# Rank-8 output correction: layout of its row factors, column factors and accumulating matmuls

A Trainium2 kernel in raw Bass, reviewed for correctness before it was run.

## The reference

~~~python
import numpy as np
import jax
import jax.numpy as jnp
def _softmax(x, axis=-1):
    return jax.nn.softmax(x, axis=axis)
def _gelu(x):
    return jax.nn.gelu(x, approximate=True)
def _silu(x):
    return jax.nn.silu(x)
def _sigmoid(x):
    return jax.nn.sigmoid(x)
def _layernorm(x, axis=-1, eps=1e-05):
    m = jnp.mean(x, axis=axis, keepdims=True)
    v = jnp.var(x, axis=axis, keepdims=True)
    return (x - m) / jnp.sqrt(v + eps)
def _scatter_add(tgt, idx, src, axis=0):
    return tgt.at[idx].add(src)
def _segment_sum(src, seg, n):
    return jax.ops.segment_sum(src, seg, n)
kernel_name = 'mk_lm_tower_d1_tok_ids4096_r4_e9ab71'
def setup_inputs(seed: int=0):
    np.random.seed(seed)
    _w = jnp.asarray
    def _rec_inputs():
        import jax
        import jax.numpy as jnp
        _rk = jax.random.key(seed)
        x = jax.random.randint(jax.random.fold_in(_rk, 1), (16, 1024), 0, 1024, jnp.int32)
        return x
    x = _rec_inputs()
    def _L0_tok_setup():
        import jax, jax.numpy as jnp
        import numpy as np
        BLOCK_SIZE = 16
        VOCAB = 1024
        N_EMBD = 64
        N_EMBD2 = 64
        B, T = (32, 256)
        def _shifted_indices(idx):
            shifts = []
            cur = idx
            for _ in range(BLOCK_SIZE):
                shifts.append(cur)
                cur = jnp.roll(cur, 1, axis=1).at[:, 0].set(VOCAB)
            return jnp.stack(shifts, 0)
        key = jax.random.key(seed)
        k1, k2, k3, k4 = jax.random.split(key, 4)
        idx = jax.random.randint(k1, (B, T), 0, VOCAB)
        wte = jax.random.normal(k2, (VOCAB + 1, N_EMBD), jnp.float32) * 0.02
        fan1 = BLOCK_SIZE * N_EMBD
        w1 = jax.random.normal(k3, (fan1, N_EMBD2), jnp.float32) / np.sqrt(fan1).astype(np.float32)
        b1 = jnp.zeros((N_EMBD2,), jnp.float32)
        w2 = jax.random.normal(k4, (N_EMBD2, VOCAB), jnp.float32) / np.sqrt(N_EMBD2).astype(np.float32)
        b2 = jnp.zeros((VOCAB,), jnp.float32)
        return {'idx': idx, 'wte': wte, 'w1': w1, 'b1': b1, 'w2': w2, 'b2': b2}
    _L0_tok_all = _L0_tok_setup()
    _L0_tok_in = {k: v for k, v in _L0_tok_all.items() if k in ('wte', 'w1', 'b1', 'w2', 'b2')}
    del _L0_tok_all
    def _L0_attn_setup():
        import jax, jax.numpy as jnp
        import numpy as np
        import math
        FACTOR = 1
        key = jax.random.key(seed)
        x = jax.random.normal(key, (8, 128, 1024), dtype=jnp.float32)
        return {'x': x}
    _L0_attn_all = _L0_attn_setup()
    _L0_attn_in = {k: v for k, v in _L0_attn_all.items() if k in ()}
    del _L0_attn_all
    def _L0_ffn_setup():
        import jax, jax.numpy as jnp
        import numpy as np
        key = jax.random.key(seed)
        k = jax.random.split(key, 6)
        x = jax.random.normal(k[0], (4, 512, 1024), jnp.float32)
        W = jax.random.normal(k[1], (1024, 1024), jnp.float32) * 0.02
        bias = jax.random.normal(k[2], (1024,), jnp.float32) * 0.02
        A = jax.random.normal(k[3], (16, 16, 1024), jnp.float32) * 0.02
        Bf = jax.random.normal(k[4], (16, 1024, 16), jnp.float32) * 0.02
        coeffs = jax.random.uniform(k[5], (16,), jnp.float32)
        scales = jnp.full((16,), 0.5, jnp.float32)
        return {'x': x, 'W': W, 'bias': bias, 'A': A, 'Bf': Bf, 'coeffs': coeffs, 'scales': scales}
    _L0_ffn_all = _L0_ffn_setup()
    _L0_ffn_in = {k: v for k, v in _L0_ffn_all.items() if k in ('W', 'bias', 'A', 'Bf', 'coeffs', 'scales')}
    del _L0_ffn_all
    return {'x': x, 'L0_tok_wte': _L0_tok_in['wte'], 'L0_tok_w1': _L0_tok_in['w1'], 'L0_tok_b1': _L0_tok_in['b1'], 'L0_tok_w2': _L0_tok_in['w2'], 'L0_tok_b2': _L0_tok_in['b2'], 'L0_ffn_W': _L0_ffn_in['W'], 'L0_ffn_bias': _L0_ffn_in['bias'], 'L0_ffn_A': _L0_ffn_in['A'], 'L0_ffn_Bf': _L0_ffn_in['Bf'], 'L0_ffn_coeffs': _L0_ffn_in['coeffs'], 'L0_ffn_scales': _L0_ffn_in['scales']}
def reference(x, L0_tok_wte, L0_tok_w1, L0_tok_b1, L0_tok_w2, L0_tok_b2, L0_ffn_W, L0_ffn_bias, L0_ffn_A, L0_ffn_Bf, L0_ffn_coeffs, L0_ffn_scales):
    import jax
    import jax.numpy as jnp
    def _L0_tok_ref(idx, wte, w1, b1, w2, b2):
        import jax, jax.numpy as jnp
        import numpy as np
        BLOCK_SIZE = 16
        VOCAB = 1024
        N_EMBD = 64
        N_EMBD2 = 64
        B, T = (32, 256)
        def _shifted_indices(idx):
            shifts = []
            cur = idx
            for _ in range(BLOCK_SIZE):
                shifts.append(cur)
                cur = jnp.roll(cur, 1, axis=1).at[:, 0].set(VOCAB)
            return jnp.stack(shifts, 0)
        sh = _shifted_indices(idx)
        emb = wte[sh]
        bsz, t = idx.shape
        x = jnp.transpose(emb, (1, 2, 0, 3)).reshape(bsz, t, BLOCK_SIZE * N_EMBD)
        h = jnp.tanh(x @ w1 + b1)
        logits = h @ w2 + b2
        return logits
    def _L0_attn_ref(x):
        import jax, jax.numpy as jnp
        import numpy as np
        import math
        FACTOR = 1
        B, C, L = x.shape
        xh = x[:, None]
        f = jnp.fft.rfft(xh, axis=-1)
        corr = jnp.fft.irfft(f * jnp.conj(f), n=L, axis=-1)
        top_k = int(FACTOR * math.log(L))
        weights, delay = jax.lax.top_k(corr, top_k)
        tmp_corr = jax.nn.softmax(weights, axis=-1)
        init_index = jnp.arange(L)
        idx = (init_index[None, None, None, None, :] + delay[..., None]) % L
        pattern = jnp.take_along_axis(xh[:, :, :, None, :], idx, axis=-1)
        delays_agg = jnp.sum(pattern * tmp_corr[..., None], axis=-2)
        return delays_agg[:, 0]
    def _L0_ffn_ref(x, W, bias, A, Bf, coeffs, scales):
        import jax, jax.numpy as jnp
        import numpy as np
        out = jnp.einsum('bsd,od->bso', x, W) + bias
        xa = jnp.einsum('bsd,erd->ebsr', x, A)
        w = coeffs * scales
        upd = jnp.einsum('ebsr,eor,e->bso', xa, Bf, w)
        return out + upd
    h = _L0_tok_ref(x, L0_tok_wte, L0_tok_w1, L0_tok_b1, L0_tok_w2, L0_tok_b2)
    h = h + _L0_attn_ref(_layernorm(h, axis=-1))
    h = h + _L0_ffn_ref(_layernorm(h, axis=-1), L0_ffn_W, L0_ffn_bias, L0_ffn_A, L0_ffn_Bf, L0_ffn_coeffs, L0_ffn_scales)
    return h
_drawn_inputs = setup_inputs
def setup_inputs(seed=0):
    import zlib
    import numpy as np
    out = dict(_drawn_inputs(seed))
    spreads = {'L0_tok_b1': (0.0, 0.1), 'L0_tok_b2': (0.0, 0.1), 'L0_ffn_scales': (0.5, 0.2)}
    factors = {'L0_ffn_bias': 3.63}
    for name, (base, spread) in spreads.items():
        noise = np.random.default_rng([zlib.crc32(name.encode()), seed]).standard_normal(out[name].shape)
        drawn = base * np.exp(spread * noise) if base else spread * noise
        out[name] = jnp.asarray(drawn.astype(out[name].dtype))
    for name, factor in factors.items():
        out[name] = (out[name] * factor).astype(out[name].dtype)
    return out
~~~

## The kernel before

This version passed the check below.

Parts that the change does not touch are left out, as marked.

~~~python
import numpy as np
import concourse.bass as bass
from concourse import mybir
from concourse.alu_op_type import AluOpType as ALU
from contextlib import ExitStack
F32 = mybir.dt.float32
F32R = mybir.dt.float32r
I32 = mybir.dt.int32
U32 = mybir.dt.uint32
ACT = mybir.ActivationFunctionType
AX = mybir.AxisListType
P = 128
NSEQ, T, L = 16, 1024, 1024
E = 64
J = 16
VOCAB = 1024
NT = T // P
NE, R = 16, 16
ER = NE * R
KC = L // P
HALF = T // 2
EPS = 1e-5
GAP = 112.0
TOPK = 6
PAD = J
SPAN = PAD + T
XW = 32
NX = 8
# ... lines 29 to 35 left out
def tower_kernel(nc, ids, wte, w1, b1, w2, b2, wT, bias, aT, bfT, coeffs, scales,
                 ident, dft, idft, acf, lags, out, force_general=False):
    ctx = ExitStack()
    with ctx:
        def sb(name, shape, dt=F32):
            return ctx.enter_context(nc.sbuf_tensor(name, shape, dt))
        def ps(name, shape):
            return ctx.enter_context(nc.psum_tensor(name, shape, F32))
        def sem(name):
            return ctx.enter_context(nc.semaphore(name))
        xbar_twice = nc.dram_tensor("xbar_twice", (2 * L,), F32, kind="Internal").ap()
        ids_sb = sb("ids_sb", [P, NSEQ * NT], I32)
        ident_sb = sb("ident_sb", [P, P])
        shift_hi = sb("shift_hi", [P, J, E], F32R)
        shift_lo = sb("shift_lo", [P, J // 2, E], F32R)
        b1_col = sb("b1_col", [P, 1])
        hbar = sb("hbar", [E + 1, P])
        w2c = sb("w2c", [E + 1, L])
        w2mean = sb("w2mean", [E + 1, 1])
        moments = sb("moments", [E + 1, E + 3])
        moments_two = sb("moments_two", [P, 2 * (E + 3)])
        last_moments = sb("last_moments", [P, 3])
        w_hi = sb("w_hi", [P, L], F32R)
        w_lo = sb("w_lo", [P, L], F32R)
        extra = [sb(f"extra{i}", [P, L], F32R) for i in range(4)]
        aT_sb = sb("aT_sb", [P, KC, ER])
        bfT_sb = sb("bfT_sb", [P, 2, L])
        bias_row = sb("bias_row", [1, L])
        er_w = sb("er_w", [P, 2])
        h_all = sb("h_all", [P, NSEQ * NT * E])
        idx_now = [sb(f"idx_now{p}", [P, NT], I32) for p in range(2)]
        gathered = [sb(f"gathered{p}", [P, 2 * NT, E]) for p in range(2)]
        et_hl = [sb(f"et_hl{p}", [P, SPAN], F32R) for p in range(2)]
        et_hh = [sb(f"et_hh{p}", [P, SPAN + 8], F32R) for p in range(2)]
        hT = [sb(f"hT{p}", [P, T]) for p in range(2)]
        u_hi = [sb(f"u_hi{p}", [P, T], F32R) for p in range(2)]
        u_lo = [sb(f"u_lo{p}", [P, T], F32R) for p in range(2)]
        xT = [sb(f"xT{p}", [P, 2 * P], F32R) for p in range(2)]
        a_sb = [sb(f"a_sb{p}", [P, NT]) for p in range(2)]
        mean_sb = [sb(f"mean_sb{p}", [P, NT]) for p in range(2)]
        u_rows = sb("u_rows", [P, NT * (2 * E + 1)])
        h_row = u_rows[:, 0:NT * (E + 1)].rearrange("p (i n) -> p i n", i=NT)
        bh_row = u_rows[:, NT * (E + 1):].rearrange("p (i e) -> p i e", i=NT)
        odd = sb("odd", [P, T + 1])
        x_row = sb("x_row", [P, NT, XW], F32R)
        prod = sb("prod", [P, NT, E + 1])
        quad = sb("quad", [P, NT])
        var = sb("var", [P, NT])
        lin = sb("lin", [P, NT])
        cert = sb("cert", [P, NT])
        cert_max = sb("cert_max", [P, NT])
        var_eps = sb("var_eps", [P, NT])
        inv_std = sb("inv_std", [P, NT])
        a_sq = sb("a_sq", [P, NT])
        var2 = sb("var2", [P, NT])
        var2_eps = sb("var2_eps", [P, NT])
        beta = sb("beta", [P, NT])
        inv_a = sb("inv_a", [P, NT])
        minus_half = sb("minus_half", [P, NT])
        obuf = sb("obuf", [P, 4, 2, L])
# ... lines 96 to 128 left out
        def y_view(hh):
            return (mix_ps, sum_ps)[hh][:, 0:4 * (E + 3)].rearrange("p (j two n) -> p j two n", j=2, two=2)
        def in_pairs(rows):
            if len(rows.shape) == 2:
                return rows.rearrange("p (two j) -> p j two", two=2)
# ... lines 134 to 149 left out
        ones_set = sem("ones_set")
        blocks_zeroed = sem("blocks_zeroed")
        blocks_set = sem("blocks_set")
        hbar_set = sem("hbar_set")
        mom_done = sem("mom_done")
        mom_kept = sem("mom_kept")
        xbar_step = sem("xbar_step")
        xbar_stored = sem("xbar_stored")
        xa_done = sem("xa_done")
        xa_kept = sem("xa_kept")
        g_done = sem("g_done")
        w_hi_set = sem("w_hi_set")
        extra_zeroed = sem("extra_zeroed")
        w_set = sem("w_set")
        g_hi_set = sem("g_hi_set")
        row0_in, rows_in = sem("row0_in"), sem("rows_in")
        acf_done = sem("acf_done")
        acf_kept = sem("acf_kept")
        idx_ready = sem("idx_ready")
        rows_gathered = [sem(f"rows_gathered{p}") for p in range(2)]
        et_done = sem("et_done")
        et_hi_kept = sem("et_hi_kept")
        et_lo_kept = sem("et_lo_kept")
        et_top_kept = sem("et_top_kept")
        et_back_kept = sem("et_back_kept")
# ... lines 175 to 211 left out
        FIRST = 4
        def in_step(k, g, u):
            return isinstance(g, int) and 2 * g + u == k
        def steps(eng, step, after_step0, after_step1):
# ... lines 216 to 228 left out
        def _(sp):
            sp.dma_start(ids_sb[:, :], ids).then_inc(ids_in, 16)
            sp.dma_start(w2c[0:E, :], w2).then_inc(w2_in, 16)
            sp.dma_start(w2c[E:E + 1, :], b2).then_inc(w2_in, 16)
            sp.dma_start(ident_sb[:, :], ident).then_inc(consts_in, 16)
            for half in range(2):
                sp.dma_start(b1_col[E * half:E * half + E, :], b1).then_inc(b1_in, 16)
# ... lines 236 to 244 left out
                for c in range(half * KC // 2, (half + 1) * KC // 2, 2):
                    sp.dma_start(wT_sb[:, c:c + 2, :], wT[P * c:P * (c + 2), :].rearrange("(c p) n -> p c n", p=P)).then_inc(wT_in[c // 2], 16)
            load_wT(0)
            sp.wait_ge(mom_kept, 5)
            for n in range(2):
                sp.dma_start(xbar_twice[L * n:L * (n + 1)].rearrange("(c p) -> c p", p=P), xbar_rows.bitcast(F32)).then_inc(xbar_stored, 16)
            sp.wait_ge(xbar_stored, 32)
            for n in range(2):
                width = L - P * n
                sp.dma_start(extra[n][:, 0:width].bitcast(F32), bass.AP(xbar_twice.tensor, 512 * n + 1, [[1, P], [1, width]])).then_inc(hankel_in, 16)
            load_wT(1)
            sp.dma_start(bfT_sb[:, :, :], bfT.rearrange("(c p) n -> p c n", p=P)).then_inc(bfT_in, 16)
            sp.wait_ge(extra_zeroed, 1)
            sp.wait_ge(w_set, 3)
            for n, row in ((0, b_hi), (1, b_lo), (5, bias_hi), (6, bias_lo), (7, bias_hi)):
                sp.dma_start(extra[0][n:n + 1, :].bitcast(F32), row.bitcast(F32)).then_inc(row0_in, 16)
            sp.wait_ge(w_set, 4)
            for n, row in ((2, g_hi), (3, g_lo), (4, g_hi)):
                sp.dma_start(extra[0][n:n + 1, :].bitcast(F32), row.bitcast(F32)).then_inc(row0_in, 16)
            sp.wait_ge(row0_in, 16 * NX)
            for i in range(1, 4):
                sp.dma_start(extra[i][XW * i:XW * i + NX, :].bitcast(F32), extra[0][0:NX, :].bitcast(F32)).then_inc(rows_in, 16)
            def step(g, u, front, mid, back):
                if back:
                    c = 2 * (g - 1) + u
                    last = not front and not mid
                    for q in range(3 if last else 4):
                        sp.wait_ge(oa_kept, NT * c + 2 * q + 2)
                        sp.wait_ge(ov_kept, NT * c + 2 * q + 2)
                        sp.dma_start(out_pairs[bass.ds(4 * c + q, 1)].rearrange("a p i o -> (a p) i o"),
                                     obuf[:, q, :, :]).then_inc(stored[q], 16)
                    if last:
                        sp.wait_ge(oa_kept, NT * c + 7)
                        sp.wait_ge(ov_kept, NT * c + 7)
# ... lines 279 to 289 left out
            with sp.If(need != 0):
                with sp.Fori(0, NSEQ * NT) as t:
                    for n, (src, used, count) in enumerate((
# ... lines 293 to 295 left out
                        dst, rows = (table[:, 0, :], src) if n == 2 else (table, src.rearrange("(c p) n -> p c n", p=P))
                        sp.dma_start(dst, rows).then_inc(g_table_in, 16)
                        wait_alone(sp, g_table_in, 96 * t + 16 * n + 16, sp_passed)
                    sp.wait_ge(g_dve, 10 * t + 10)
# ... lines 300 to 302 left out
        def _(pool):
            def gather(s, p, uses):
                ge(pool, et_done, uses)
                pool.tensor_copy(idx_now[p][:, :], ids_sb[:, bass.ds(NT * s, NT)]).then_inc(idx_ready, 1)
                wait_alone(pool, idx_ready, s + 1, pool_passed)
            def gather_rows(p, i):
                pool.indirect_dma_start(
                    gathered[p][:, i, :], None, wte,
                    bass.IndirectOffsetOnAxis(ap=idx_now[p][:, i:i + 1].bitcast(U32), axis=0),
                ).then_inc(rows_gathered[p], 16)
            pool.wait_ge(ids_in, 16)
            gather(0, 0, 0)
            for i in range(NT):
                gather_rows(0, i)
            pool.memset(x_row[:, :, :].bitcast(F32), 0.0)
            pool.memset(minus_half[:, :], -0.5)
            pool.memset(g_ones[:, :], 1.0)
            pool.memset(cert_max[:, :], -3.0e38)
            pool.memset(h_row[:, :, E:E + 1], 2.0).then_inc(zeros_set, 1)
            pool.wait_ge(zeros_set, 1)
            pool.memset(x_row[:, :, 0:2].bitcast(F32), 1.0).then_inc(zeros_set, 1)
            def step(g, u, front, mid, back, last=False):
                a, b = 2 * g + u, 2 * g + u - 1
                more = front and not last
                if more:
                    gather(a + 1, 1 - u, a)
                    for i in range(NT // 2):
                        gather_rows(1 - u, i)
                if in_step(1, g, u):
                    pool.wait_ge(acf_done, 1)
                    for i in range(4):
                        last_fill = pool.memset(extra[i][:, :].bitcast(F32), 0.0)
                    last_fill.then_inc(extra_zeroed, 1)
                if mid:
                    pb = 1 - u
                    wait_alone(pool, var_ready, b + 1, pool_passed)
                    pool.tensor_scalar(var_eps[:, :], var[:, :], EPS, None, ALU.add).then_inc(scal_step, 1)
                    wait_alone(pool, scal_step, 7 * b + 1, pool_passed)
                    pool.tensor_tensor(inv_std[:, :], var_eps[:, :], minus_half[:, :], ALU.pow).then_inc(scal_step, 1)
                    wait_alone(pool, scal_step, 7 * b + 2, pool_passed)
                    pool.tensor_scalar(a_sb[pb][:, :], inv_std[:, :], 1.0, None, ALU.add).then_inc(scal_step, 1)
                    wait_alone(pool, scal_step, 7 * b + 3, pool_passed)
                    pool.tensor_tensor(a_sq[:, :], a_sb[pb][:, :], a_sb[pb][:, :], ALU.mult).then_inc(scal_step, 1)
                    wait_alone(pool, scal_step, 7 * b + 4, pool_passed)
                    pool.tensor_tensor(var2[:, :], a_sq[:, :], var[:, :], ALU.mult).then_inc(scal_step, 1)
                    wait_alone(pool, scal_step, 7 * b + 5, pool_passed)
                    pool.tensor_scalar(var2_eps[:, :], var2[:, :], EPS, None, ALU.add).then_inc(scal_step, 1)
                    wait_alone(pool, scal_step, 7 * b + 6, pool_passed)
                    pool.tensor_tensor(beta[:, :], var2_eps[:, :], minus_half[:, :], ALU.pow).then_inc(scal_step, 1)
                    if in_step(1, g, u):
                        pool.wait_ge(g_done, 1)
# ... lines 354 to 377 left out
        def _(act):
            act.wait_ge(b1_in, 32)
            nc.scalar.activation(hbar[0:E, :], b1_col[0:E, 0:1].to_broadcast([E, P]), ACT.Tanh).then_inc(hbar_set, 1)
            act.wait_ge(w2T_done, 1)
            for n, bank in enumerate((sum_ps, mix_ps)):
                nc.scalar.copy(w2cT[:, 4 * n:4 * n + 4, :],
                               bank[:, 0:4 * (E + 1)].rearrange("p (c n) -> p c n", c=4)).then_inc(w2T_kept, 1)
            act.wait_ge(w1_in, 32)
            nc.scalar.copy(shift_hi[:, :, :], w1_ld).then_inc(shift_hi_set, 1)
            def tile_out(c, pc, i):
                q = i // 2
# ... lines 389 to 393 left out
            def step(g, u, front, mid, back):
                a, b, c = 2 * g + u, 2 * g + u - 1, 2 * (g - 1) + u
                pb = 1 - u
                def keep_et_hi():
                    act.wait_ge(et_done, a + 1)
                    for odd_tiles in range(2):
                        nc.scalar.copy(tiles_of(et_hl[u][0:E, PAD:SPAN], odd_tiles),
                                       pair_bank(et_ps, odd_tiles)).then_inc(et_hi_kept, 1)
                def keep_et_back():
                    act.wait_ge(et_hi_kept, 2 * a + 2)
                    nc.scalar.copy(et_hh[u][E:P, PAD + 8:PAD + 8 + T], et_hl[u][0:E, PAD:SPAN].bitcast(F32)).then_inc(et_back_kept, 1)
                def keep_odd(hh):
                    act.wait_ge(conv_done, 2 * a + hh + 1)
                    ge(act, shifts_added, 2 * a + hh)
                    n = HALF - hh
                    nc.scalar.copy(odd[0:E, HALF * hh + 1:HALF * hh + 1 + n], conv_ps[E:P, 0:n]).then_inc(odd_kept, 1)
                def take_tanh(hh):
                    act.wait_ge(shifts_added, 2 * a + hh + 1)
                    rows = slice(E * hh, E * (hh + 1))
                    nc.scalar.activation(hT[u][rows, 0:HALF], hT[u][rows, 0:HALF], ACT.Tanh,
                                         bias=b1_col[rows, 0:1]).then_inc(tanh_done, 1)
                if back:
                    tile_out(c, u, 0)
# ... lines 417 to 427 left out
                if in_step(0, g, u):
                    act.wait_ge(pad_conv_done, 1)
                    nc.scalar.copy(odd[0:E, 0:1], conv_ps[E:P, 0:1]).then_inc(pad_conv_kept, 1)
                if back:
                    tile_out(c, u, 2)
                    tile_out(c, u, 3)
                if mid:
                    act.wait_ge(tanh_done, 2 * b + 2)
                    nc.scalar.copy(u_hi[pb][0:E, 0:HALF], hT[pb][0:E, 0:HALF])
                    nc.scalar.copy(hT[pb][E:P, HALF:T].bitcast(F32R), hT[pb][E:P, 0:HALF])
                    nc.scalar.copy(u_hi[pb][0:E, HALF:T], hT[pb][E:P, 0:HALF]).then_inc(h_hi_kept, 1)
                if in_step(1, g, u):
                    act.wait_ge(g_done, 1)
                    nc.scalar.copy(g_hi, o_ps[E:E + 1, 0:2, :].rearrange("p a n -> p (a n)")).then_inc(g_hi_set, 1)
                if front:
                    keep_odd(0)
                if back:
                    tile_out(c, u, 4)
                if front:
                    take_tanh(0)
                if back:
                    tile_out(c, u, 5)
                if back and not front:
                    tile_out(c, u, 6)
                if mid:
                    act.wait_ge(ut_done, b + 1)
                    for odd_tiles in range(2):
                        nc.scalar.copy(tiles_of(u_hi[pb][E:P, :], odd_tiles), pair_bank(sum_ps, odd_tiles)).then_inc(hi_kept, 1)
                    act.wait_ge(xt_done, b + 1)
                    nc.scalar.copy(xT[pb][:, :], et_ps[:, 0:2 * P]).then_inc(xt_kept, 1)
                if front:
                    keep_odd(1)
                if front:
                    take_tanh(1)
                if back and front:
                    tile_out(c, u, 6)
                if back:
                    tile_out(c, u, 7)
            steps(act, step, lambda: None, lambda: None)
            act.wait_ge(flag_set, 1)
            need = act.value_load(flag[0:1, 0:1], min_val=0, max_val=1)
            with act.If(need != 0):
                with act.Fori(0, NSEQ * NT) as t:
                    act.wait_ge(g_pe, 11 * t + 1)
                    nc.scalar.copy(g_hT[0:E + 1, 0:P], mix_ps[0:E + 1, 0:P]).then_inc(g_act, 1)
                    act.wait_ge(g_pe, 11 * t + 3)
                    nc.scalar.copy(hT[1][:, :], o_ps[:, 2:4, :].rearrange("p a n -> p (a n)")).then_inc(g_act, 1)
                    act.wait_ge(g_pe, 11 * t + 4)
                    spec = gathered[0][:, :, :].rearrange("p i n -> p (i n)")
# ... lines 477 to 482 left out
                    act.wait_ge(g_pe, 11 * t + 6)
                    nc.scalar.copy(hT[1][:, :], o_ps[:, 2:4, :].rearrange("p a n -> p (a n)")).then_inc(g_act, 1)
                    act.wait_ge(g_pe, 11 * t + 7)
                    nc.scalar.copy(gathered[1][:, :, :].rearrange("p i n -> p (i n)"),
                                   o_ps[:, 0:2, :].rearrange("p a n -> p (a n)")).then_inc(g_act, 1)
                    act.wait_ge(g_pe, 11 * t + 9)
                    nc.scalar.copy(hT[1][:, :], o_ps[:, 2:4, :].rearrange("p a n -> p (a n)")).then_inc(g_act, 1)
        @block.vector
        def _(dve):
# ... lines 492 to 497 left out
            dve.wait_ge(w2_mean, 1)
            nc.vector.tensor_scalar(w2c[:, :], w2c[:, :], w2mean[:, 0:1], None, ALU.subtract).then_inc(w2_centred, 1)
            dve.wait_ge(pad_in, 16)
            for p in range(2):
                nc.vector.tensor_copy(et_hh[p][0:E, 0:PAD], pad_col[:, 0:1].to_broadcast([E, PAD]))
                nc.vector.tensor_copy(et_hh[p][E:P, 0:PAD + 8], pad_col[:, 0:1].to_broadcast([E, PAD + 8]))
                nc.vector.tensor_copy(et_hl[p][0:E, 0:PAD], pad_col[:, 0:1].to_broadcast([E, PAD])).then_inc(pads_hi, 1)
            dve.wait_ge(pads_hi, 2)
            for p in range(2):
                nc.vector.tensor_tensor(et_hl[p][E:P, 0:PAD], pad_col[:, 0:1].to_broadcast([E, PAD]),
                                        et_hl[p][0:E, 0:PAD].bitcast(F32), ALU.subtract).then_inc(pads_set, 1)
            dve.wait_ge(mom_done, 1)
            nc.vector.tensor_copy(moments[:, E + 1:E + 2], w2mean[:, :])
# ... lines 511 to 515 left out
            for half in range(2):
                rows, js = slice(E * half, E * half + E), slice(J // 2 * half, J // 2 * (half + 1))
                nc.vector.tensor_tensor(shift_lo[rows, :, :], w1_ld[rows, js, :], shift_hi[rows, js, :].bitcast(F32),
                                        ALU.subtract).then_inc(shift_set, 1)
            dve.wait_ge(mom_done, 3)
            nc.vector.tensor_copy(last_moments[:, :], o_ps[:, 2, 1:4])
# ... lines 522 to 550 left out
            def least_gap():
                dve.wait_ge(acf_done, 1)
                nc.vector.reduce_max(verdict[0:1, 1:2], o_ps[0:1, 2, :], AX.X).then_inc(acf_kept, 1)
                dve.wait_ge(acf_kept, 1)
                nc.vector.scalar_tensor_tensor(verdict[0:1, 2:3], o_ps[0:1, 3, 0:1], 1.0 - 1.0 / 512, verdict[0:1, 1:2],
                                               ALU.mult, ALU.subtract).then_inc(acf_kept, 1)
            def weight_halves():
                nc.vector.tensor_copy(b_hi, w2c[E:E + 1, :])
                nc.vector.tensor_copy(w_hi[0:E, :], w2c[0:E, :]).then_inc(w_hi_set, 1)
                dve.wait_ge(w_hi_set, 1)
                nc.vector.tensor_tensor(w_lo[0:E, :], w2c[0:E, :], w_hi[0:E, :].bitcast(F32), ALU.subtract).then_inc(w_set, 1)
                nc.vector.tensor_tensor(b_lo, w2c[E:E + 1, :], b_hi.bitcast(F32), ALU.subtract).then_inc(w_set, 1)
                nc.vector.tensor_copy(bias_hi, bias_row[:, :]).then_inc(w_hi_set, 1)
                dve.wait_ge(w_hi_set, 2)
                nc.vector.tensor_tensor(bias_lo, bias_row[:, :], bias_hi.bitcast(F32), ALU.subtract).then_inc(w_set, 1)
            gw = o_ps[0:E, 0:2, :].rearrange("p a n -> p (a n)")
            gb = o_ps[E:E + 1, 0:2, :].rearrange("p a n -> p (a n)")
            def g_hi_halves():
                dve.wait_ge(g_done, 1)
                nc.vector.tensor_copy(w_hi[E:P, :], gw).then_inc(w_hi_set, 1)
                dve.wait_ge(g_hi_set, 1)
                nc.vector.tensor_tensor(g_lo, gb, g_hi.bitcast(F32), ALU.subtract).then_inc(w_set, 1)
            def g_lo_half():
                dve.wait_ge(w_hi_set, 3)
                nc.vector.tensor_tensor(w_lo[E:P, :], gw, w_hi[E:P, :].bitcast(F32), ALU.subtract).then_inc(w_set, 1)
            def give_verdict():
                dve.wait_ge(v_pool, 1)
# ... lines 578 to 587 left out
            def step(g, u, front, mid, back):
# ... lines 589 to 593 left out
                def keep_et_lo():
                    for odd_tiles in range(2):
                        dve.wait_ge(et_hi_kept, 2 * a + odd_tiles + 1)
                        hi, lo = (tiles_of(et_hl[u][r:r + E, PAD:SPAN], odd_tiles) for r in (0, E))
                        nc.vector.tensor_tensor(lo, pair_bank(et_ps, odd_tiles), hi.bitcast(F32), ALU.subtract).then_inc(et_lo_kept, 1)
                def keep_et_top():
                    dve.wait_ge(et_hi_kept, 2 * a + 2)
                    nc.vector.tensor_copy(et_hh[u][0:E, PAD:SPAN], et_hl[u][0:E, PAD:SPAN].bitcast(F32)).then_inc(et_top_kept, 1)
                def add_shifts(hh):
                    dve.wait_ge(odd_kept, 2 * a + hh + 1)
                    cols = slice(HALF * hh, HALF * (hh + 1))
                    nc.vector.tensor_tensor(hT[u][E * hh:E * hh + E, 0:HALF], conv_ps[0:E, :], odd[0:E, cols],
                                            ALU.add).then_inc(shifts_added, 1)
                def variance(hh):
                    dve.wait_ge(h_ready, b + 1)
                    dve.wait_ge(y_done, 2 * b + hh + 1)
                    y, pairs = y_view(hh), slice(2 * hh, 2 * hh + 2)
                    products = prod[:, 4 * hh:4 * hh + 4, :].rearrange("p (j two) n -> p j two n", two=2)
                    nc.vector.tensor_tensor(products, y[:, :, :, 0:E + 1], in_pairs(h_row)[:, pairs], ALU.mult).then_inc(prod_ready, 1)
                    nc.vector.tensor_scalar(in_pairs(mean_sb[pb][:, :])[:, pairs], y[:, :, :, E + 1], last_moments[:, 1:2],
                                            None, ALU.add)
                    nc.vector.tensor_scalar(in_pairs(lin[:, :])[:, pairs], y[:, :, :, E + 2], last_moments[:, 2:3], None, ALU.add)
                    dve.wait_ge(prod_ready, 2 * b + hh + 1)
                    nc.vector.tensor_reduce(in_pairs(quad[:, :])[:, pairs], products, AX.X, ALU.add).then_inc(quad_ready, 1)
                def scale_h():
                    dve.wait_ge(scal_step, 7 * b + 7)
                    nc.vector.tensor_tensor(bh_row, h_row[:, :, 0:E],
                                            beta[:, :].unsqueeze(2).to_broadcast([P, NT, E]), ALU.mult).then_inc(u_ready, 1)
                    nc.vector.reciprocal(inv_a[:, :], a_sb[pb][:, :]).then_inc(x_step, 1)
                    nc.vector.tensor_copy(x_row[:, :, 2:4], beta[:, :].unsqueeze(2).to_broadcast([P, NT, 2])).then_inc(x_step, 1)
                    dve.wait_ge(x_step, 3 * b + 1)
                    nc.vector.tensor_copy(x_row[:, :, 5:7], inv_a[:, :].unsqueeze(2).to_broadcast([P, NT, 2])).then_inc(x_step, 1)
                    dve.wait_ge(x_step, 3 * b + 2)
                    nc.vector.tensor_tensor(x_row[:, :, 4], beta[:, :], x_row[:, :, 2].bitcast(F32), ALU.subtract)
                    dve.wait_ge(x_step, 3 * b + 3)
                    nc.vector.tensor_tensor(x_row[:, :, 7], inv_a[:, :], x_row[:, :, 5].bitcast(F32),
                                            ALU.subtract).then_inc(x_ready, 1)
                if back:
                    tile_out(c, u, 0)
                if mid and not in_step(1, g, u):
                    variance(0)
                if front:
                    keep_et_lo()
                if back:
                    tile_out(c, u, 1)
                if mid and in_step(1, g, u):
                    variance(0)
                if mid:
# ... lines 642 to 660 left out
                if mid:
                    dve.wait_ge(h_hi_kept, b + 1)
                    nc.vector.tensor_tensor(u_lo[pb][0:E, 0:HALF], hT[pb][0:E, 0:HALF], u_hi[pb][0:E, 0:HALF].bitcast(F32), ALU.subtract)
                    nc.vector.tensor_tensor(u_lo[pb][0:E, HALF:T], hT[pb][E:P, 0:HALF], hT[pb][E:P, HALF:T],
                                            ALU.subtract).then_inc(h_lo_kept, 1)
                if in_step(1, g, u):
                    least_gap()
# ... lines 668 to 684 left out
                if mid:
                    for odd_tiles in range(2):
                        dve.wait_ge(hi_kept, 2 * b + odd_tiles + 1)
                        nc.vector.tensor_tensor(tiles_of(u_lo[pb][E:P, :], odd_tiles), pair_bank(sum_ps, odd_tiles),
                                                tiles_of(u_hi[pb][E:P, :], odd_tiles).bitcast(F32), ALU.subtract).then_inc(lo_kept, 1)
                if in_step(0, g, u):
                    keep_xa()
# ... lines 692 to 706 left out
            with dve.If(need != 0):
# ... lines 708 to 712 left out
                LINKS = 26
                with dve.Fori(0, NSEQ * NT) as t:
                    count = [0]
                    def link(ins):
                        count[0] += 1
                        ins.then_inc(g_link, 1)
                        wait_alone(dve, g_link, LINKS * t + count[0], dve_passed)
                    def variance_eps(src, col):
                        for n in range(2):
                            last = nc.vector.bn_stats(g_stats[:, 6 * n:6 * n + 6], src[:, 512 * n:512 * (n + 1)])
                        link(last)
                        link(nc.vector.bn_aggr(g_mv[:, :], g_stats[:, :]))
                        nc.vector.tensor_scalar(g_row[:, col:col + 1], g_mv[:, 1:2], EPS, None, ALU.add).then_inc(g_dve, 1)
                    link(nc.vector.tensor_copy(prod[:, 0, 0:E], h_all[:, bass.ds(E * t, E)]))
                    nc.vector.memset(prod[:, 0, E:E + 1], 1.0).then_inc(g_dve, 1)
# ... lines 728 to 731 left out
                    dve.wait_ge(g_pool, 2 * t + 1)
                    nc.vector.tensor_scalar(ab0, left, g_mv[:, 0:1], g_row[:, 1:2], ALU.subtract, ALU.mult).then_inc(g_dve, 1)
                    dve.wait_ge(g_pe, 11 * t + 5)
                    link(nc.vector.tensor_copy(ab0, right))
# ... lines 736 to 766 left out
                    dve.wait_ge(g_pool, 2 * t + 2)
                    nc.vector.tensor_scalar(ab0, rows, g_mv[:, 0:1], g_row[:, 5:6], ALU.subtract, ALU.mult).then_inc(g_dve, 1)
                    dve.wait_ge(g_pe, 11 * t + 10)
                    for n in range(2):
# ... lines 771 to 773 left out
                    dve.wait_ge(g_pe, 11 * t + 11)
                    nc.vector.tensor_tensor(g_hT[:, :], rows, left, ALU.add).then_inc(g_dve, 1)
                    dve.wait_ge(g_stored, 16 * t + 16)
                    assert count[0] == LINKS, count
        @block.tensor
        def _(pe):
# ... lines 780 to 792 left out
            pe.wait_ge(ones_set, 1)
            mm(o_ps[0:E + 1, 1, 0:1], moments[:, 0:E + 1], hbar[:, 0:1], start=True, stop=True).then_inc(mom_done, 1)
            pe.wait_ge(mom_kept, 2)
            mm(o_ps[:, 2, 0:1], hbar[:, :], moments[:, E + 2:E + 3], start=True, stop=True)
            mm(o_ps[:, 2, 1:4], hbar[E:E + 1, :], moments[E:E + 1, E:E + 3], start=True, stop=True).then_inc(mom_done, 1)
            def conv(u, col, width):
                for m in range(J // 2):
                    mm(conv_ps[:, 0:width], shift_hi[:, 2 * m:2 * m + 2, :], et_hl[u][:, col - 2 * m:col - 2 * m + width],
# ... lines 801 to 804 left out
                return last
            tr(o_ps[:, 3, 0:E + 1], hbar[:, :], ident_sb[0:E + 1, 0:E + 1]).then_inc(mom_done, 1)
            def padding_conv():
                pe.wait_ge(shift_set, 2)
                pe.wait_ge(pads_set, 2)
                conv(0, J - 2, 2).then_inc(pad_conv_done, 1)
            def xbar_by_rows():
                pe.wait_ge(mom_kept, 4)
                tr(o_ps[0:KC, 0, 0:P], xbar_col[:, :], ident_sb[:, :]).then_inc(mom_done, 1)
            def xa_product():
                pe.wait_ge(aT_in, 16)
# ... lines 816 to 831 left out
            def xbar_correlation():
# ... lines 833 to 836 left out
                for c in range(KC):
                    last = mm(o_ps[0:1, 3, 0:1], xbar_col[:, c:c + 1], xbar_col[:, c:c + 1], start=(c == 0), stop=(c == KC - 1))
                last.then_inc(acf_done, 1)
            def step(g, u, front, mid, back):
                a, b, c = 2 * g + u, 2 * g + u - 1, 2 * (g - 1) + u
                pb = 1 - u
                def tile_product(i):
                    if i == 0:
                        pe.wait_ge(h_hi_kept, c + 1)
                        pe.wait_ge(h_lo_kept, c + 1)
                        pe.wait_ge(hi_kept, 2 * c + 2)
                        pe.wait_ge(lo_kept, 2 * c + 2)
                        pe.wait_ge(xt_kept, c + 1)
                    if i == 1 and in_step(2, g, u):
                        pe.wait_ge(rows_in, 48)
                    ge(pe, oa_kept, NT * c + i - 1)
                    ge(pe, ov_kept, NT * c + i - 1)
                    cols = slice(P * i, P * (i + 1))
                    factors = ((u_hi[u][:, cols], w_hi), (u_lo[u][:, cols], w_hi), (u_hi[u][:, cols], w_lo),
                               (xT[u][:, P * (i // 4):P * (i // 4 + 1)], extra[i % 4]))
                    for n in range(2):
                        for f, (lhsT, rhs) in enumerate(factors):
                            last = mm(o_ps[:, 2 * (i % 2) + n, :], lhsT, rhs[:, 512 * n:512 * (n + 1)],
                                      start=(f == 0), stop=(f == len(factors) - 1))
                    last.then_inc(o_done, 1)
                def transpose_rows():
                    pe.wait_ge(rows_gathered[u], 16 * NT * (g + 1))
                    ge(pe, et_lo_kept, 2 * a)
                    ge(pe, xt_kept, a - 1)
                    for j in range(NT // 2):
                        last = tr(et_ps[:, P * j:P * (j + 1)],
                                  gathered[u][:, 2 * j:2 * j + 2, :].rearrange("p i e -> p (i e)"), ident_sb[:, :])
                    last.then_inc(et_done, 1)
                def transpose_h():
                    ge(pe, hi_kept, 2 * b)
                    ge(pe, lo_kept, 2 * b)
# ... lines 873 to 925 left out
                if back:
                    tile_product(4)
                    tile_product(5)
                if back and not front:
                    tile_product(6)
                if mid:
                    pe.wait_ge(u_ready, b + 1)
                    for j in range(NT // 2):
                        last = tr(sum_ps[:, P * j:P * (j + 1)], bh_row[:, 2 * j:2 * j + 2, :].rearrange("p i e -> p (i e)"),
                                  ident_sb[:, :])
                    last.then_inc(ut_done, 1)
                    pe.wait_ge(x_ready, b + 1)
                    ge(pe, et_lo_kept, 2 * (a + front))
                    for hh in range(2):
                        last = tr(et_ps[:, P * hh:P * (hh + 1)],
                                  x_row[:, 4 * hh:4 * hh + 4, :].bitcast(F32).rearrange("p i x -> p (i x)"), ident_sb[:, :])
                    last.then_inc(xt_done, 1)
                if front:
                    conv_half(1)
                if back and front:
                    tile_product(6)
                if back:
                    tile_product(7)
            def after_step0():
                pe.wait_ge(xa_kept, 2)
                for n in range(2):
                    last = tr(mix_ps[:, (E + 1) * n:(E + 1) * (n + 1)], xa_sb[:, P * n:P * (n + 1)], ident_sb[0:E + 1, 0:E + 1])
                last.then_inc(xa_done, 1)
            def after_step1():
                pe.wait_ge(w_set, 5)
                pe.wait_ge(acf_kept, 2)
                pe.wait_ge(row0_in, 16 * NX)
            pe.wait_ge(blocks_set, 2)
            steps(pe, step, after_step0, after_step1)
            pe.wait_ge(flag_set, 1)
            need = pe.value_load(flag[0:1, 0:1], min_val=0, max_val=1)
            with pe.If(need != 0):
# ... lines 963 to 982 left out
                with pe.Fori(0, NSEQ * NT) as t:
                    pe.wait_ge(g_dve, 10 * t + 1)
                    tr(mix_ps[0:E + 1, 0:P], prod[:, 0, :], ident_sb[:, :]).then_inc(g_pe, 1)
                    pe.wait_ge(g_act, 7 * t + 1)
                    for n in range(2):
                        mm(left[:, 512 * n:512 * (n + 1)], g_hT[0:E + 1, 0:P], w2c[:, 512 * n:512 * (n + 1)], start=True, stop=True)
                    mm(sum_ps[:, 0:1], g_hT[0:E + 1, 0:P], w2mean[:, :], start=True, stop=True).then_inc(g_pe, 1)
                    pe.wait_ge(g_dve, 10 * t + 3)
                    transpose_all()
# ... lines 992 to 1023 left out
def kernel(**inputs):
# ... lines 1025 to 1037 left out
    arrays = {
# ... lines 1039 to 1049 left out
        "lags": np.tile(np.arange(L, dtype=np.float32), (P, 1)),
# ... lines 1051 to 1053 left out
    args = {n: nc.dram_tensor(f"in_{n}", v.shape, mybir.dt.from_np(v.dtype), kind="ExternalInput").ap()
            for n, v in arrays.items()}
    out = nc.dram_tensor("out", (NSEQ, T, L), F32, kind="ExternalOutput").ap()
# ... lines 1057 to 1060 left out
~~~

## The change

The last term of each output tile has only eight meaningful contraction rows, yet it ran as a full 128-row matmul against four mostly zero `extra` buffers. The new version keeps one copy of the eight rows in each 32-partition strip of `extra[0]`, and writes two copies of the per-row factors into `x_row`. Each output bank then takes its correction from its own strip with an eight-row matmul. This drops two `extra` buffers, the zero fill on GpSimd and its semaphore.

~~~diff
--- before.py
+++ after.py
@@ -56,9 +56,9 @@
         moments_two = sb("moments_two", [P, 2 * (E + 3)])
         last_moments = sb("last_moments", [P, 3])
         w_hi = sb("w_hi", [P, L], F32R)
         w_lo = sb("w_lo", [P, L], F32R)
-        extra = [sb(f"extra{i}", [P, L], F32R) for i in range(4)]
+        extra = [sb(f"extra{i}", [P, L], F32R) for i in range(2)]
         aT_sb = sb("aT_sb", [P, KC, ER])
         bfT_sb = sb("bfT_sb", [P, 2, L])
         bias_row = sb("bias_row", [1, L])
         er_w = sb("er_w", [P, 2])
@@ -69,16 +69,16 @@
         et_hh = [sb(f"et_hh{p}", [P, SPAN + 8], F32R) for p in range(2)]
         hT = [sb(f"hT{p}", [P, T]) for p in range(2)]
         u_hi = [sb(f"u_hi{p}", [P, T], F32R) for p in range(2)]
         u_lo = [sb(f"u_lo{p}", [P, T], F32R) for p in range(2)]
-        xT = [sb(f"xT{p}", [P, 2 * P], F32R) for p in range(2)]
+        xT = [sb(f"xT{p}", [P, NT // 2 * P], F32R) for p in range(2)]
         a_sb = [sb(f"a_sb{p}", [P, NT]) for p in range(2)]
         mean_sb = [sb(f"mean_sb{p}", [P, NT]) for p in range(2)]
         u_rows = sb("u_rows", [P, NT * (2 * E + 1)])
         h_row = u_rows[:, 0:NT * (E + 1)].rearrange("p (i n) -> p i n", i=NT)
         bh_row = u_rows[:, NT * (E + 1):].rearrange("p (i e) -> p i e", i=NT)
         odd = sb("odd", [P, T + 1])
-        x_row = sb("x_row", [P, NT, XW], F32R)
+        x_row = sb("x_row", [P, NT, 2, XW], F32R)
         prod = sb("prod", [P, NT, E + 1])
         quad = sb("quad", [P, NT])
         var = sb("var", [P, NT])
         lin = sb("lin", [P, NT])
@@ -158,9 +158,8 @@
         xa_done = sem("xa_done")
         xa_kept = sem("xa_kept")
         g_done = sem("g_done")
         w_hi_set = sem("w_hi_set")
-        extra_zeroed = sem("extra_zeroed")
         w_set = sem("w_set")
         g_hi_set = sem("g_hi_set")
         row0_in, rows_in = sem("row0_in"), sem("rows_in")
         acf_done = sem("acf_done")
@@ -253,18 +252,18 @@
                 width = L - P * n
                 sp.dma_start(extra[n][:, 0:width].bitcast(F32), bass.AP(xbar_twice.tensor, 512 * n + 1, [[1, P], [1, width]])).then_inc(hankel_in, 16)
             load_wT(1)
             sp.dma_start(bfT_sb[:, :, :], bfT.rearrange("(c p) n -> p c n", p=P)).then_inc(bfT_in, 16)
-            sp.wait_ge(extra_zeroed, 1)
+            sp.wait_ge(acf_done, 1)
             sp.wait_ge(w_set, 3)
             for n, row in ((0, b_hi), (1, b_lo), (5, bias_hi), (6, bias_lo), (7, bias_hi)):
                 sp.dma_start(extra[0][n:n + 1, :].bitcast(F32), row.bitcast(F32)).then_inc(row0_in, 16)
             sp.wait_ge(w_set, 4)
             for n, row in ((2, g_hi), (3, g_lo), (4, g_hi)):
                 sp.dma_start(extra[0][n:n + 1, :].bitcast(F32), row.bitcast(F32)).then_inc(row0_in, 16)
             sp.wait_ge(row0_in, 16 * NX)
             for i in range(1, 4):
-                sp.dma_start(extra[i][XW * i:XW * i + NX, :].bitcast(F32), extra[0][0:NX, :].bitcast(F32)).then_inc(rows_in, 16)
+                sp.dma_start(extra[0][XW * i:XW * i + NX, :].bitcast(F32), extra[0][0:NX, :].bitcast(F32)).then_inc(rows_in, 16)
             def step(g, u, front, mid, back):
                 if back:
                     c = 2 * (g - 1) + u
                     last = not front and not mid
@@ -313,27 +312,22 @@
             pool.wait_ge(ids_in, 16)
             gather(0, 0, 0)
             for i in range(NT):
                 gather_rows(0, i)
-            pool.memset(x_row[:, :, :].bitcast(F32), 0.0)
+            pool.memset(x_row[:, :, :, :].bitcast(F32), 0.0)
             pool.memset(minus_half[:, :], -0.5)
             pool.memset(g_ones[:, :], 1.0)
             pool.memset(cert_max[:, :], -3.0e38)
             pool.memset(h_row[:, :, E:E + 1], 2.0).then_inc(zeros_set, 1)
             pool.wait_ge(zeros_set, 1)
-            pool.memset(x_row[:, :, 0:2].bitcast(F32), 1.0).then_inc(zeros_set, 1)
+            pool.memset(x_row[:, :, :, 0:2].bitcast(F32), 1.0).then_inc(zeros_set, 1)
             def step(g, u, front, mid, back, last=False):
                 a, b = 2 * g + u, 2 * g + u - 1
                 more = front and not last
                 if more:
                     gather(a + 1, 1 - u, a)
                     for i in range(NT // 2):
                         gather_rows(1 - u, i)
-                if in_step(1, g, u):
-                    pool.wait_ge(acf_done, 1)
-                    for i in range(4):
-                        last_fill = pool.memset(extra[i][:, :].bitcast(F32), 0.0)
-                    last_fill.then_inc(extra_zeroed, 1)
                 if mid:
                     pb = 1 - u
                     wait_alone(pool, var_ready, b + 1, pool_passed)
                     pool.tensor_scalar(var_eps[:, :], var[:, :], EPS, None, ALU.add).then_inc(scal_step, 1)
@@ -453,9 +447,9 @@
                     act.wait_ge(ut_done, b + 1)
                     for odd_tiles in range(2):
                         nc.scalar.copy(tiles_of(u_hi[pb][E:P, :], odd_tiles), pair_bank(sum_ps, odd_tiles)).then_inc(hi_kept, 1)
                     act.wait_ge(xt_done, b + 1)
-                    nc.scalar.copy(xT[pb][:, :], et_ps[:, 0:2 * P]).then_inc(xt_kept, 1)
+                    nc.scalar.copy(xT[pb][:, :], et_ps[:, :]).then_inc(xt_kept, 1)
                 if front:
                     keep_odd(1)
                 if front:
                     take_tanh(1)
@@ -614,20 +608,22 @@
                                             None, ALU.add)
                     nc.vector.tensor_scalar(in_pairs(lin[:, :])[:, pairs], y[:, :, :, E + 2], last_moments[:, 2:3], None, ALU.add)
                     dve.wait_ge(prod_ready, 2 * b + hh + 1)
                     nc.vector.tensor_reduce(in_pairs(quad[:, :])[:, pairs], products, AX.X, ALU.add).then_inc(quad_ready, 1)
+                def both(col):
+                    return col[:, :].unsqueeze(2).to_broadcast([P, NT, 2])
                 def scale_h():
                     dve.wait_ge(scal_step, 7 * b + 7)
                     nc.vector.tensor_tensor(bh_row, h_row[:, :, 0:E],
                                             beta[:, :].unsqueeze(2).to_broadcast([P, NT, E]), ALU.mult).then_inc(u_ready, 1)
                     nc.vector.reciprocal(inv_a[:, :], a_sb[pb][:, :]).then_inc(x_step, 1)
-                    nc.vector.tensor_copy(x_row[:, :, 2:4], beta[:, :].unsqueeze(2).to_broadcast([P, NT, 2])).then_inc(x_step, 1)
+                    nc.vector.tensor_copy(x_row[:, :, :, 2:4], both(beta).unsqueeze(3).to_broadcast([P, NT, 2, 2])).then_inc(x_step, 1)
                     dve.wait_ge(x_step, 3 * b + 1)
-                    nc.vector.tensor_copy(x_row[:, :, 5:7], inv_a[:, :].unsqueeze(2).to_broadcast([P, NT, 2])).then_inc(x_step, 1)
+                    nc.vector.tensor_copy(x_row[:, :, :, 5:7], both(inv_a).unsqueeze(3).to_broadcast([P, NT, 2, 2])).then_inc(x_step, 1)
                     dve.wait_ge(x_step, 3 * b + 2)
-                    nc.vector.tensor_tensor(x_row[:, :, 4], beta[:, :], x_row[:, :, 2].bitcast(F32), ALU.subtract)
+                    nc.vector.tensor_tensor(x_row[:, :, :, 4], both(beta), x_row[:, :, :, 2].bitcast(F32), ALU.subtract)
                     dve.wait_ge(x_step, 3 * b + 3)
-                    nc.vector.tensor_tensor(x_row[:, :, 7], inv_a[:, :], x_row[:, :, 5].bitcast(F32),
+                    nc.vector.tensor_tensor(x_row[:, :, :, 7], both(inv_a), x_row[:, :, :, 5].bitcast(F32),
                                             ALU.subtract).then_inc(x_ready, 1)
                 if back:
                     tile_out(c, u, 0)
                 if mid and not in_step(1, g, u):
@@ -846,19 +842,22 @@
                         pe.wait_ge(h_lo_kept, c + 1)
                         pe.wait_ge(hi_kept, 2 * c + 2)
                         pe.wait_ge(lo_kept, 2 * c + 2)
                         pe.wait_ge(xt_kept, c + 1)
-                    if i == 1 and in_step(2, g, u):
-                        pe.wait_ge(rows_in, 48)
                     ge(pe, oa_kept, NT * c + i - 1)
                     ge(pe, ov_kept, NT * c + i - 1)
                     cols = slice(P * i, P * (i + 1))
-                    factors = ((u_hi[u][:, cols], w_hi), (u_lo[u][:, cols], w_hi), (u_hi[u][:, cols], w_lo),
-                               (xT[u][:, P * (i // 4):P * (i // 4 + 1)], extra[i % 4]))
+                    factors = ((u_hi[u][:, cols], w_hi), (u_lo[u][:, cols], w_hi), (u_hi[u][:, cols], w_lo))
                     for n in range(2):
                         for f, (lhsT, rhs) in enumerate(factors):
-                            last = mm(o_ps[:, 2 * (i % 2) + n, :], lhsT, rhs[:, 512 * n:512 * (n + 1)],
-                                      start=(f == 0), stop=(f == len(factors) - 1))
+                            mm(o_ps[:, 2 * (i % 2) + n, :], lhsT, rhs[:, 512 * n:512 * (n + 1)], start=(f == 0), stop=False)
+                    if i == 0 and in_step(2, g, u):
+                        pe.wait_ge(rows_in, 48)
+                    for n in range(2):
+                        k = 2 * (i % 2) + n
+                        rows = slice(XW * k, XW * k + NX)
+                        last = mm(o_ps[:, k, :], xT[u][rows, P * (i // 2):P * (i // 2 + 1)],
+                                  extra[0][rows, 512 * n:512 * (n + 1)], start=False, stop=True)
                     last.then_inc(o_done, 1)
                 def transpose_rows():
                     pe.wait_ge(rows_gathered[u], 16 * NT * (g + 1))
                     ge(pe, et_lo_kept, 2 * a)
@@ -935,11 +934,11 @@
                                   ident_sb[:, :])
                     last.then_inc(ut_done, 1)
                     pe.wait_ge(x_ready, b + 1)
                     ge(pe, et_lo_kept, 2 * (a + front))
-                    for hh in range(2):
-                        last = tr(et_ps[:, P * hh:P * (hh + 1)],
-                                  x_row[:, 4 * hh:4 * hh + 4, :].bitcast(F32).rearrange("p i x -> p (i x)"), ident_sb[:, :])
+                    for q in range(NT // 2):
+                        last = tr(et_ps[:, P * q:P * (q + 1)],
+                                  x_row[:, 2 * q:2 * q + 2, :, :].bitcast(F32).rearrange("p i d x -> p (i d x)"), ident_sb[:, :])
                     last.then_inc(xt_done, 1)
                 if front:
                     conv_half(1)
                 if back and front:
~~~

## The check

The check is the build for the chip, then a run in the instruction-level simulator with its race detector on. The run must end, and the outputs must be finite and agree with the reference within bounds. The ways it can end:

A. it passes
B. a data race: two accesses to the same memory (SBUF, PSUM or DRAM) that nothing orders, a PSUM bank conflict among them
C. a semaphore race: a wait that different increments can meet, or an increment or clear that is not ordered with a wait and can change what the wait sees
D. deadlock or hang: instructions wait on each other for ever, whether the build finds the cycle, the simulator stops, or the run times out
E. NaN or inf turns up in an output or on the way
F. wrong values: finite, but they differ from the reference by more than the check allows
G. a read of memory that was never written or still holds another tile's data, or an access out of bounds
H. the build refuses the kernel: no space, an operand or instruction that the hardware rules do not allow, or a check of the builder such as low-precision accumulation
I. the chip stops the program with an error

## The review, before the run

**Strip placement (least trusted).** The new matmul uses `rows = slice(XW * k, XW * k + NX)` with k = 0..3, so operands start at partitions 0, 32, 64 and 96.
- Both operands start at the same partition and K = 8 fits a 32-row strip. The Trainium skill's TensorE page lists 0/32/64/96 as row-tile positions.
- The visible kernel already has a K = 1 matmul at partition 64 (`hbar[E:E + 1, :]`), but none at 32 or 96 and no visible float32r matmul on a partial strip. The `mm` helper is hidden, so a builder rule is the main residual risk.

**Layout.** `"p i d x -> p (i d x)"` over tiles 2q and 2q+1 puts tile i, copy d, factor x on partition 64·(i%2) + 32·d + x, in column block q.
- The reader takes k = 2·(i%2) + n and block `i // 2`, which is the same place with d = n.
- For i = 5, n = 1 this gives k = 3, partitions 96..103 and columns 256..383. Transpose q = 2 writes exactly those.
- Factor order (1, 1, β hi, β hi, β lo, 1/a hi, 1/a hi, 1/a lo) still matches rows b_hi, b_lo, g_hi, g_lo, g_hi, bias_hi, bias_lo, bias_hi.

**`extra[0]` reuse.** SP now waits `acf_done` directly. That increment sits on the last correlation matmul, the event that previously released the Pool fill.
- The hankel DMA writes precede those matmuls through `hankel_in`, so the write-after-write is ordered transitively.
- Row DMAs post 8 × 16 = 128 on `row0_in`, and SP waits `16 * NX` = 128 before replicating.
- The three copies read partitions 0..7 and write 32..39, 64..71 and 96..103, all disjoint. They post 48 on `rows_in`.
- The PE wait for 48 moved from tile 1 to tile 0, which is needed because tile 0 now uses strips 0 and 1. It stands before the first correction matmul.

**Uninitialised data.** Without the fill, other rows of `extra[0]` keep hankel values, but only the eight copied rows per strip are read. All of `x_row` is zeroed, so the 128-column transposes read written data.

**PSUM groups.** Each bank gets `start` at f = 0, two more accumulations, then the correction with `stop=True`.
- The n = 0 and n = 1 groups are open together in different banks, so neither clears the other's written bits.
- Strip k writes only bank k, so different strips never write one bank.
- `o_done` is on the n = 1 correction, last in PE order, so both banks are complete. The `oa_kept`/`ov_kept` guards for bank reuse are unchanged.

**`et_ps` and `xT`.** `transpose_rows` already fills four 128-column blocks, so 512 columns exist. Four x transposes fill the whole bank before `xt_done`, and `xT` is [128, 512], so `et_ps[:, :]` matches if the hidden declaration is one bank.
- Writes wait `et_lo_kept`. The next row transposes wait `xt_kept`.
- `xT[pb]` is rewritten only after `xt_done`, which PE posts after the previous step's tile 7, the last reader of that parity.

**`x_row` writes.** `both(beta)` is [128, 8, 2], and `unsqueeze(3)` broadcasts it to [128, 8, 2, 2], three free dimensions like `products`. `x_step` still gets three increments per trip (waits 3b+1..3b+3). The next trip's overwrite stays ordered behind the transposes by `tile_out` waiting on later PE work.

**Semaphores and progress.** The shown users of `extra_zeroed` are both removed. `acf_done` has a single increment. SP's wait depends on a subset of its former chain, and PE's wait in step 2 needs only copies that depend on work from steps 0 and 1. No cycle appears.

**Numerics.** The dropped products were against zero rows. Order and precision of the rest are unchanged.

**Space.** `extra` frees 8 KiB per partition. `xT` adds 2 KiB and `x_row` adds 1 KiB. A hidden alias of `extra[2]` or `extra[3]` would break construction, but none is visible.

Chances: A 0.81, B 0.04, C 0.01, D 0.01, E 0.01, F 0.03, G 0.01, H 0.07, I 0.01.

Forecast: A

## The result

The version passed the check. It also gave the right result on a Trainium2 chip.

## Which parts matter

Each of these was run through the same check:

- the change without its part at lines 266 to 317 (from `sp.dma_start(extra[i][XW * i:XW * i + NX, :].bitcast(F32), extra[0][0:`) of the kernel before: was refused by the build ("IndexError: list index out of range /   line 1056, in kernel: tower_kernel(nc, out=out, **args) /   line 227, in tower_kernel: @block.sync")
- the change without its part at lines 850 to 941 (from `if i == 1 and in_step(2, g, u):`) of the kernel before: was refused by the build ("ValueError: Input dims and shape must have the same length. input_dims = [["p"], ["i"], ["x"]], input_shape = [128, 4, 2, 32] /   line 774, in tower_kernel: @block.tensor /   line 955, in _: steps(pe, step, after_step0, after_step1)")

## Why

The version holds because writer, reader and index moved together at each place the change touches. The run passed with the race detector on.

**Factor placement.** The transposes use `"p i d x -> p (i d x)"` over tiles 2q and 2q+1. Factor x of tile i, copy d, lands on partition 64·(i%2) + 32·d + x, in column block i // 2. The matmul reads `rows = slice(XW * k, XW * k + NX)` with `k = 2 * (i % 2) + n`, and `P * (i // 2)`.
- For i = 3, n = 0 that is k = 2, partitions 64 to 71, columns 128 to 255. Transpose q = 1 put tile 3, copy 0 there.
- Keeping the old `i // 4` would have paired tile 2 with tile 0's factors, giving finite wrong values (not run).

**Leftover data in `extra[0]`.** The zero fill is gone, so most rows keep Hankel data.
- It does no harm because the right operand is `extra[0][rows, 512 * n:512 * (n + 1)]`, eight rows per strip.
- All eight are written: rows 0 to 7 by eight DMAs, and the other three strips by copies of them.
- A contraction over a whole 32-row strip would have met Hankel rows against the zeroed part of `x_row`. Their product is zero while that data is finite, so the exact slice matters less for the values than for not depending on that (not run).

**Overwriting the Hankel rows.** SP now has `sp.wait_ge(acf_done, 1)`. PE posts that on the last product of `xbar_correlation`, after its earlier reads in program order. The old fill waited on the same event. Without this wait, the first row DMAs would rest on `w_set` at 3. In the lines shown, the three subtractions behind that count wait only on `w_hi_set`, and where `weight_halves` stands against the wait on `acf_done` in `least_gap` is left out. A race with the correlation is therefore possible but not established (not run).

**Strip copies before use.** Tile 0 uses k = 0 and 1, so it already needs the copy at partitions 32 to 39. The wait moved to `if i == 0 and in_step(2, g, u):` with `pe.wait_ge(rows_in, 48)`, ahead of the corrections. Three copies of 16 make exactly 48. Left at i = 1, tile 0 would have read strip 1 with nothing shown that orders it after its DMA (not run).

**PSUM.** Each bank is opened by f = 0 and closed by its own correction with `start=False, stop=True`. Two groups are open at once, but in different banks. `o_done` sits on the n = 1 correction, the last matmul of the tile, so both banks are complete when it counts.

**`et_ps` and `xT`.** The x transposes now cover all four blocks.
- They wait for `et_lo_kept`, so the embedding transposes have been read out of `et_ps`.
- The next row transposes wait `ge(pe, xt_kept, a - 1)`, so the copy into `xT` has been made.
- `xT` grew to `NT // 2 * P` = 512 columns.

**What the runs with a part left out show.** Putting back the DMA part ended in "IndexError: list index out of range" in the sync block, since `extra[2]` no longer exists. Putting back the tensor part ended in a ValueError, because the three-name pattern met `input_shape = [128, 4, 2, 32]`. Both show that the parts must change together, and neither reached a simulation.

**Not settled.** No run isolates the moved `rows_in` wait, the `acf_done` wait or the strip index. Some links, such as PE's wait on `hankel_in`, its reads of the Hankel rows and the body of `tile_out`, are in lines left out. Whether the new form is faster is not shown.

## On a chip

The chip run is reported as giving the right result, so that point is closed for the run made. The Trainium skill's page on PSUM says that two row tiles writing one bank and quadrant together can raise an error or give silently wrong sums; by the code, strip k writes only bank k, so the four corrections never pair up in that way. Nothing shown covers timing.

## The review in hindsight

The forecast was A and the result was A. The deciding step was working out partition 64·(i%2) + 32·d + x and checking it at i = 5, n = 1 against the transpose that writes it. The second was seeing that tile 0 now uses strips 0 and 1, so the `rows_in` wait had to move ahead of its corrections.

The place it trusted least was the eight-row float32r matmul at partitions 32 and 96, with 0.07 on H. The build accepted the form and the chip result was right, so that doubt is answered for this shape.

One step was looser than the rest. "The next trip's overwrite stays ordered behind the transposes by `tile_out` waiting on later PE work" was stated without the counts. They can be partly worked out: `tile_product(0)` waits `xt_kept` of c + 1, with c = b − 1, so the previous trip's x transposes are done before the tile that `tile_out` consumes. The final link lies in lines left out. The conclusion agrees with the pass.

## What to carry to other kernels

When a padded full-height matmul is cut down to a strip, work out the partition and column of one element from the transpose that writes it, and compare them with the slice that reads it. Then list which strips the first consumer now needs: a wait that was early enough for the old buffers may have to move up. When a fill is dropped, check that each remaining read touches only rows written since, and that the wait the fill carried has passed to the next writer. Row tiles that may run together should write different PSUM banks, as the Trainium skill's page on PSUM warns.
